# A change to a kernel

A Trainium2 kernel in Tile for eight cores. Each change is traced through the code before it is run; then its result is given, and at the end why.

## The inputs

From the reference program:

~~~python
kernel_name = 'mk_flamingo_gated_d1_seqx_r8_c86733'
~~~

The reference program's inputs, by name, type and shape, before any split over the cores:

~~~text
x: bfloat16 [32, 56, 128]
ctx_768: bfloat16 [32, 1500, 96]
g_xattn: bfloat16 [1]
g_ffn: bfloat16 [1]
L0_xattn_Wq: bfloat16 [128, 128]
L0_xattn_bq: bfloat16 [128]
L0_xattn_Wk: bfloat16 [96, 128]
L0_xattn_bk: bfloat16 [128]
L0_xattn_Wv: bfloat16 [96, 128]
L0_xattn_bv: bfloat16 [128]
L0_xattn_Wo: bfloat16 [128, 128]
L0_xattn_bo: bfloat16 [128]
L0_ffn_Wg: bfloat16 [128, 8]
L0_ffn_bg: bfloat16 [8]
L0_ffn_W1: bfloat16 [8, 128, 512]
L0_ffn_b1: bfloat16 [8, 512]
L0_ffn_W2: bfloat16 [8, 512, 128]
L0_ffn_b2: bfloat16 [8, 128]
~~~

## The kernel

This version passes the check below.

~~~python
import contextlib
import numpy as np
import concourse.bass as bass
import concourse.tile as tile
from concourse import mybir
BF = mybir.dt.bfloat16
F32 = mybir.dt.float32
I32 = mybir.dt.int32
ALU = mybir.AluOpType
ACT = mybir.ActivationFunctionType
AX = mybir.AxisListType
NB, NQ, KC, NCH, D, CD, E, HID = 4, 56, 125, 12, 128, 96, 8, 512
NG, N = 2, 112
EPS_LN = 1e-5
EPS_G = 1e-12
DEN_LO, DEN_HI = 1e-20, 1e30
def input_shard_spec():
    return {
        "x": (("core_a", "core_b", "hbm"), None, None),
        "ctx_768": (("core_a", "core_b", "hbm"), None, None),
    }
def kernel(tc, ins, outs):
    nc = tc.nc
    with contextlib.ExitStack() as st:
        _body(tc, nc, ins, outs[0], st)
def _body(tc, nc, ins, out, st):
    x, ctx = ins["x"], ins["ctx_768"]
    const = st.enter_context(tc.sbuf_pool(name="const", bufs=1))
    work = st.enter_context(tc.sbuf_pool(name="work", bufs=2))
    ppool = st.enter_context(tc.sbuf_pool(name="ppool", bufs=5))
    ps_s = st.enter_context(tc.psum_pool(name="ps_s", bufs=2))
    ps_a = st.enter_context(tc.psum_pool(name="ps_a", bufs=1))
    ps_m = st.enter_context(tc.psum_pool(name="ps_m", bufs=1))
    def s_tile():
        return ps_s.tile([128, 3, 512], F32, name="sps")
    def m_tile(dt=F32):
        return ps_m.tile([128, 512 if dt == F32 else 1024], dt, name="mps")
    def a_tile(dt=F32):
        return ps_a.tile([128, 512 if dt == F32 else 1024], dt, name="acc")
    def ld(name, shape, src, eng, dt=BF, slow=False):
        t = const.tile(shape, dt, name=name)
        eng.dma_start(out=t[:], in_=src, allow_slow_non_contiguous=slow)
        return t
    def row(v):
        return v.rearrange("(o p) -> o p", o=1)
    def col(v):
        return v.rearrange("(p o) -> p o", o=1)
    sp, aq = nc.sync, nc.scalar
    hp = np.arange(128) // 8
    m4 = (hp[:, None] % 4 == np.arange(4)[None]).astype(np.float32)
    m16 = (hp[:, None] == np.arange(16)[None]).astype(np.float32)
    s12 = np.zeros((128, 2), np.float32)
    s12[1:, 0] = 1.0
    s12[0, 1] = 1.0
    cst = nc.inline_tensor(np.concatenate([m4, s12, m16, m4 * np.float32(8 ** -0.5)], 1))
    def ctxsrc(b):
        return ctx[b].rearrange("(p c) d -> p c d", c=NCH)
    xs = [const.tile([N, D], BF, name=f"x{g}") for g in range(NG)]
    ctxs = [const.tile([KC, NCH, CD], BF, name=f"ctx{b}") for b in range(NB)]
    def ldx(g):
        sp.dma_start(out=xs[g][:], in_=x[2 * g:2 * g + 2, :, :].rearrange("b q d -> (b q) d"))
    ldx(0)
    sp.dma_start(out=ctxs[0][:, 0:6, :], in_=ctxsrc(0)[:, 0:6, :])
    wk = ld("wk", [CD, D], ins["L0_xattn_Wk"][:, :], aq)
    wq = ld("wq", [D, D], ins["L0_xattn_Wq"][:, :], aq)
    nc.scalar.preload_act_table(ACT.Exp)
    bq = ld("bq", [1, D], row(ins["L0_xattn_bq"]), sp)
    cf = ld("cf", [128, 26], cst[:], aq, dt=F32)
    sp.dma_start(out=ctxs[0][:, 6:12, :], in_=ctxsrc(0)[:, 6:12, :])
    wv = ld("wv", [CD, D], ins["L0_xattn_Wv"][:, :], sp)
    sp.dma_start(out=ctxs[1][:], in_=ctxsrc(1))
    ldx(1)
    x3 = ld("x3", [NQ, D], x[3, :, :], sp)
    gxf = const.tile([128, 2], BF, name="gxf")
    sp.dma_start(out=gxf[:, 0:1], in_=row(ins["g_xattn"]).to_broadcast([128, 1]), allow_slow_non_contiguous=True)
    sp.dma_start(out=gxf[:, 1:2], in_=row(ins["g_ffn"]).to_broadcast([128, 1]), allow_slow_non_contiguous=True)
    for b in (2, 3):
        sp.dma_start(out=ctxs[b][:], in_=ctxsrc(b))
    wo = ld("wo", [D, D], ins["L0_xattn_Wo"][:, :], sp)
    bv = ld("bv", [D, 1], col(ins["L0_xattn_bv"]), sp, slow=True)
    bo = ld("bo", [1, D], row(ins["L0_xattn_bo"]), sp)
    w1 = ld("w1", [D, E, HID], ins["L0_ffn_W1"].rearrange("e d h -> d e h"), sp)
    w1b = ld("w1b", [D, E, HID], ins["L0_ffn_W1"][:, 0, :].unsqueeze(0).to_broadcast([D, E, HID]), sp)
    w2 = ld("w2", [128, E, 4, D], ins["L0_ffn_W2"].rearrange("e (p j) d -> p e j d", j=4), sp)
    wg = ld("wg", [D, E], ins["L0_ffn_Wg"][:, :], sp)
    bg = ld("bg", [1, E], row(ins["L0_ffn_bg"]), sp)
    b2 = const.tile([128, E, D], BF, name="b2")
    nc.gpsimd.memset(b2[:], 0.0)
    sp.dma_start(out=b2[0:1, :, :], in_=ins["L0_ffn_b2"][:, :].unsqueeze(0))
    mask4, mask16, mask4s = cf[:, 0:4], cf[:, 6:22], cf[:, 22:26]
    wz = const.tile([128, 512], BF, name="wz")
    nc.vector.memset(wz[:], 0.0)
    ident = const.tile([128, 128], BF, name="ident")
    nc.gpsimd.memset(ident[:], 1.0)
    nc.gpsimd.affine_select(out=ident[:], in_=ident[:], compare_op=ALU.is_equal, fill=0.0, base=0,
                            pattern=[[-1, 128]], channel_multiplier=1)
    nhalf = const.tile([128, 1], F32, name="nhalf")
    nc.gpsimd.memset(nhalf[:], -0.5)
    ones = const.tile([128, 128], BF, name="ones")
    nc.gpsimd.memset(ones[:], 1.0)
    ee = const.tile([128, 8], F32, name="ee")
    nc.gpsimd.memset(ee[:], float(np.e))
    kT = [const.tile([128, NCH, KC], BF, name=f"kT{b}") for b in range(NB)]
    vv = [const.tile([KC, NCH, D], BF, name=f"v{b}") for b in range(NB)]
    def layernorm(src, tag):
        fin = layernorm_a(src, tag)
        return fin()
    def layernorm_a(src, tag, n=N):
        stt = work.tile([n, 6], F32, name=f"bst{tag}")
        mv = work.tile([n, 2], F32, name=f"mv{tag}")
        rs = work.tile([n, 1], F32, name=f"rs{tag}")
        xn = work.tile([n, D], BF, name=f"xn{tag}")
        nc.vector.bn_stats(stt[:], src[:])
        nc.vector.bn_aggr(mv[:], stt[:])
        nc.vector.tensor_scalar(rs[:], mv[:, 1:2], EPS_LN, None, op0=ALU.add)
        nc.gpsimd.tensor_tensor(rs[:], rs[:], nhalf[:n, :], op=ALU.pow)
        def fin():
            nc.vector.tensor_scalar(xn[:], src[:], mv[:, 0:1], rs[:], op0=ALU.subtract, op1=ALU.mult)
            return xn
        return fin
    OT = [const.tile([128, N], BF, name=f"OT{g}") for g in range(NG)]
    qbd, qx, qp, qt = {}, {}, {}, {}
    def queries_a(g, new=m_tile):
        tp = new(BF)
        nc.tensor.transpose(tp[:, 0:N], qx[g][:], ident[:N, :N])
        qx[g] = work.tile([128, N], BF, name=f"xnTa{g}")
        nc.vector.tensor_copy(qx[g][:], tp[:, 0:N])
    def queries_b(g, new=m_tile):
        q = qt[g] = new()
        nc.tensor.matmul(q[:, 0:N], lhsT=bq[:], rhs=ones[0:1, 0:N], start=True, stop=False)
        nc.tensor.matmul(q[:, 0:N], lhsT=wq[:], rhs=qx[g][:], start=False, stop=True)
        qp[g] = q[:, 0:N]
    def blockdiag(b, eng):
        qb = const.tile([128, 4, NQ], BF, name=f"qbd{b}")
        o = NQ * (b % 2)
        eng.tensor_tensor(qb[:], qp[b // 2][:, o:o + NQ].unsqueeze(1).to_broadcast([128, 4, NQ]),
                          mask4s.unsqueeze(2).to_broadcast([128, 4, NQ]), op=ALU.mult)
        qbd[b] = qb[:].rearrange("p h n -> p (h n)")
    def keep_q(g):
        q = const.tile([128, N], F32, name=f"qs{g}")
        nc.vector.tensor_copy(q[:], qp[g])
        qp[g] = q[:]
    cTs = {}
    def kv_piece(b, kind, c0, c1, tile=None, act=False, also=None):
        n = c1 - c0
        if b not in cTs:
            cTs[b] = work.tile([CD, NCH, KC], BF, name="cT")
        cT = cTs[b]
        copy = nc.scalar.copy if act else nc.vector.tensor_copy
        if kind == "T":
            full = m_tile()[:, :] if tile is None else tile
            tp = full.bitcast(BF)
            tpv = tp[:, 0:128 * n].rearrange("p (c k) -> p c k", c=n)
            for c in range(n):
                nc.tensor.transpose(tpv[:CD, c, 0:KC], ctxs[b][:, c0 + c, :], ident[:KC, :KC])
            if also:
                also[0](full[:, 384:512])
            copy(cT[:, c0:c1, :], tpv[:CD, :, 0:KC])
            if also:
                also[1]()
        elif kind == "K":
            kp = m_tile()[:, :] if tile is None else tile
            rhs = cT[:, c0:c1, :].rearrange("p c k -> p (c k)")
            if act or tile is not None:
                nc.tensor.matmul(kp[:, 0:KC * n], lhsT=wk[:], rhs=rhs, start=True, stop=True)
            else:
                for r in range(4):
                    nc.tensor.matmul(kp[32 * r:32 * r + 32, 0:KC * n], lhsT=wk[:, 32 * r:32 * r + 32], rhs=rhs,
                                     start=True, stop=True, tile_position=(0, 32 * r), skip_group_check=True)
            copy(kT[b][:, c0:c1, :].rearrange("p c k -> p (c k)"), kp[:, 0:KC * n])
        else:
            vp = m_tile() if tile is None else tile
            for c in range(n):
                for r in range(4):
                    hi = min(KC, 32 * r + 32)
                    nc.tensor.matmul(vp[32 * r:hi, c * D:(c + 1) * D], lhsT=cT[:, c0 + c, 32 * r:hi], rhs=wv[:],
                                     start=(c == 0), stop=(c == n - 1), tile_position=(0, 32 * r), skip_group_check=True)
            copy(vv[b][:, c0:c1, :].rearrange("p c d -> p (c d)"), vp[:KC, :])
    banks = [(pr, r) for pr in range(6) for r in range(4)]
    sq, pq = {}, {}
    accs = {}
    def QK(U):
        b, u = divmod(U, 8)
        t = s_tile()
        for cc in range(2):
            for i, (pr, r) in enumerate(banks[3 * u:3 * u + 3]):
                nc.tensor.matmul(t[:KC, i, 224 * cc:224 * cc + 224], lhsT=kT[b][32 * r:32 * r + 32, 2 * pr + cc, :],
                                 rhs=qbd[b][32 * r:32 * r + 32, :], start=(cc == 0), stop=(cc == 1),
                                 skip_group_check=True, tile_position=(32 * r, 0))
        sq[U] = t
    def EXP(U):
        p = ppool.tile([KC, 3, 448], BF, name="p")
        nc.scalar.activation(p[:], sq.pop(U)[:KC, :, 0:448], ACT.Exp)
        pq[U] = p
    def AV(b, pr):
        if pr == 0:
            accs[b] = a_tile()
        acc = accs[b]
        for part in range(2):
            for cc in range(2):
                c = 2 * pr + cc
                for r in range(4):
                    u, i = divmod(4 * pr + r, 3)
                    lhsT = vv[b][:, c, 32 * r:32 * r + 32] if part == 0 else ones[:KC, 0:32]
                    nc.tensor.matmul(acc[32 * r:32 * r + 32, 224 * part:224 * part + 224], lhsT=lhsT,
                                     rhs=pq[8 * b + u][:, i, 224 * cc:224 * cc + 224], start=(c == 0 and part == 0),
                                     stop=(c == NCH - 1), skip_group_check=True, tile_position=(0, 32 * r))
    flag = const.tile([128, 1], I32, name="flag")
    tms = {}
    sden = const.tile([128, NB, NQ], F32, name="sden")
    def post_a(b):
        acc = accs[b]
        tms[b] = work.tile([128, 2, 4, NQ], F32, name="tm")
        av = acc[:, 0:448].rearrange("p (s h q) -> p s h q", s=2, h=4)
        if b < NB - 1:
            nc.vector.tensor_tensor(tms[b][:], av, mask4.unsqueeze(1).unsqueeze(3).to_broadcast([128, 2, 4, NQ]), op=ALU.mult)
        else:
            for i in range(2):
                nc.vector.tensor_tensor(tms[b][:, i, :, :], av[:, i, :, :], mask4.unsqueeze(2).to_broadcast([128, 4, NQ]),
                                        op=ALU.mult)
    def post_b(b, step):
        tm = tms[b]
        o = OT[b // 2][:, NQ * (b % 2):NQ * (b % 2) + NQ]
        if step == 0:
            nc.vector.tensor_reduce(sden[:, b, :], tm[:, 1, :, :].rearrange("p h q -> p q h"), axis=AX.X, op=ALU.add)
        elif step == 1:
            rc = work.tile([128, NQ], F32, name="rc")
            nc.vector.reciprocal(rc[:], sden[:, b, :])
            tms[b, 1] = rc
            rd = work.tile([128, 2, NQ], F32, name="rd")
            nc.gpsimd.tensor_tensor(rd[:], tm[:, 0, 0:2, :], tm[:, 0, 2:4, :], op=ALU.add)
            nc.gpsimd.tensor_tensor(rd[:, 0, :], rd[:, 0, :], rd[:, 1, :], op=ALU.add)
            tms[b, 2] = rd
        else:
            nc.vector.tensor_tensor(o, tms[b, 2][:, 0, :], tms[b, 1][:], op=ALU.mult)
    mm = const.tile([128, 4], F32, name="mm")
    def range_part(i, lo, hi):
        sd = sden[:, lo:hi, :].rearrange("p b q -> p (b q)")
        nc.vector.tensor_reduce(mm[:, i:i + 1], sd, axis=AX.X, op=ALU.min)
        nc.vector.tensor_reduce(mm[:, 2 + i:3 + i], sd, axis=AX.X, op=ALU.max)
    def range_check():
        nok = work.tile([128, 4], BF, name="nok")
        nc.vector.tensor_scalar(mm[:, 0:2], mm[:, 0:2], DEN_LO, None, op0=ALU.is_ge)
        nc.vector.tensor_scalar(mm[:, 2:4], mm[:, 2:4], DEN_HI, None, op0=ALU.is_le)
        nc.vector.tensor_scalar(nok[:], mm[:], -1.0, 1.0, op0=ALU.mult, op1=ALU.add)
        bp = m_tile()
        nc.tensor.matmul(bp[:, 0:4], lhsT=ones[:], rhs=nok[:], start=True, stop=True)
        nb = work.tile([128, 1], F32, name="nb")
        nc.vector.tensor_reduce(nb[:], bp[:, 0:4], axis=AX.X, op=ALU.max)
        nc.vector.tensor_scalar(flag[:], nb[:], 0.5, None, op0=ALU.is_ge)
    def exact_attention():
        for b in range(NB):
            acc = m_tile()
            for r in range(4):
                for hf in range(2):
                    t = s_tile()
                    for i in range(3):
                        nc.tensor.matmul(t[:N, i, 0:500], lhsT=qbd[b][32 * r:32 * r + 32, N * hf:N * hf + N],
                                         rhs=kT[b][32 * r:32 * r + 32, 4 * i:4 * i + 4, :].rearrange("p c k -> p (c k)"),
                                         start=True, stop=True, tile_position=(32 * r, 0))
                    nm = work.tile([N, 1], F32, name="nm")
                    nc.vector.tensor_reduce(nm[:], t[:N, :, 0:500], axis=AX.XY, op=ALU.max, negate=True)
                    p = work.tile([N, 3, 500], BF, name="pe")
                    sm = work.tile([N, 1], F32, name="sme")
                    nc.scalar.activation(p[:], t[:N, :, 0:500], ACT.Exp, bias=nm[:], accum_out=sm[:])
                    nc.vector.reciprocal(sm[:], sm[:])
                    nc.vector.tensor_scalar(p[:], p[:], sm[:], None, op0=ALU.mult)
                    tp = s_tile()[:].rearrange("p a b -> p (a b)").bitcast(BF).rearrange("p (a b) -> p a b", a=3)
                    pf = p[:].rearrange("p a k -> p (a k)")
                    for c in range(NCH):
                        nc.tensor.transpose(tp[:KC, c // 4, N * (c % 4):N * (c % 4) + N], pf[:, KC * c:KC * c + KC],
                                            ident[:N, :N])
                    pT = work.tile([KC, 3, 4 * N], BF, name="pT")
                    nc.vector.tensor_copy(pT[:], tp[:KC, :, 0:4 * N])
                    for c in range(NCH):
                        nc.tensor.matmul(acc[32 * r:32 * r + 32, N * hf:N * hf + N], lhsT=vv[b][:, c, 32 * r:32 * r + 32],
                                         rhs=pT[:, c // 4, N * (c % 4):N * (c % 4) + N], start=(c == 0 and hf == 0),
                                         stop=(c == NCH - 1), skip_group_check=True, tile_position=(0, 32 * r))
            tm = work.tile([128, 4, NQ], F32, name="tme")
            nc.vector.tensor_tensor(tm[:], acc[:, 0:224].rearrange("p (h q) -> p h q", h=4),
                                    mask4.unsqueeze(2).to_broadcast([128, 4, NQ]), op=ALU.mult)
            o = OT[b // 2][:, NQ * (b % 2):NQ * (b % 2) + NQ]
            with nc.allow_low_precision("one nonzero term per sum"):
                nc.vector.tensor_reduce(o, tm[:].rearrange("p h q -> p q h"), axis=AX.X, op=ALU.add)
    tg = const.tile([128, 2], F32, name="tg")
    tgx, tgf = tg[:, 0:1], tg[:, 1:2]
    xb = {}
    def bv_rows():
        nc.gpsimd.tensor_copy(bvb[:], bv[:].to_broadcast([128, 128]))
    bvb = const.tile([128, 128], BF, name="bvb")
    def residual_bias():
        bps = qt[1][:, 128:128 + D]
        nc.tensor.matmul(bps, lhsT=bvb[:], rhs=wo[:], start=True, stop=False)
        nc.tensor.matmul(bps, lhsT=ones[0:1, :], rhs=bo[:], start=False, stop=True)
        btg = const.tile([128, D], F32, name="btg")
        nc.vector.tensor_scalar(btg[:], bps, tgx, None, op0=ALU.mult)
        for g in range(NG):
            xb[g] = const.tile([N, D], F32, name=f"xb{g}")
            nc.gpsimd.tensor_tensor(xb[g][:], xs[g][:], btg[:N, :], op=ALU.add)
        xb[3] = const.tile([NQ, D], F32, name="xb3")
        nc.gpsimd.tensor_tensor(xb[3][:], x3[:], btg[:NQ, :], op=ALU.add)
    def w1_prep(e0, e1):
        for e in range(e0, e1):
            nc.gpsimd.tensor_tensor(w1[:, e, :], w1[:, e, :], w1b[:, e, :], op=ALU.subtract)
        if e1 == E:
            sp.dma_start(out=w1[0:1, :, :], in_=ins["L0_ffn_b1"][:, :].unsqueeze(0))
    S = [dict() for _ in range(NG)]
    H = {2: {}, 3: {}}
    def half_norm(b):
        ap = m_tile()
        o = NQ * (b - 2)
        nc.tensor.matmul(ap[:NQ, 0:D], lhsT=OT[1][:, o:o + NQ], rhs=wo[:], start=True, stop=True)
        x2 = work.tile([NQ, D], F32, name=f"x2h{b}")
        res = xb[1][0:NQ, :] if b == 2 else xb[3][:]
        nc.vector.scalar_tensor_tensor(x2[:], ap[:NQ, 0:D], tgx[:NQ, :], res, op0=ALU.mult, op1=ALU.add)
        H[b]["xn"] = layernorm_a(x2, f"h{b}", NQ)
    def half_fin(b):
        H[b]["xn"] = H[b]["xn"]()
    def half_transpose(b):
        xn = H[b]["xn"]
        o = NQ * (b - 2)
        tp = m_tile(BF)
        nc.tensor.transpose(tp[:, 0:NQ], xn[:], ident[:NQ, :NQ])
        nc.vector.tensor_scalar(S[1]["xf"][:, o:o + NQ], tp[:, 0:NQ], cf[:, 4:5], cf[:, 5:6], op0=ALU.mult, op1=ALU.add)
        nc.vector.tensor_copy(S[1]["xg"][:, o:o + NQ], tp[:, 0:NQ])
    def half_up(b, t, j0, j1, bank):
        o = NQ * (b - 2)
        for i in range(j0, j1):
            e, jj = divmod(i, 4)
            j = i - j0
            nc.tensor.matmul(t[:, bank + j // 8, (j % 8) * NQ:(j % 8) * NQ + NQ], lhsT=w1[:, e, jj:HID:4],
                             rhs=S[1]["xf"][:, o:o + NQ], start=True, stop=True)
    def half_gelu(b, t, j0, j1, bank):
        o = NQ * (b - 2)
        a = (j1 - j0) // 8
        nc.scalar.activation(S[1]["h"][:, j0:j1, o:o + NQ].rearrange("p (a i) n -> p a i n", a=a),
                             t[:, bank:bank + a, 0:8 * NQ].rearrange("p a (i n) -> p a i n", n=NQ), ACT.Gelu_apprx_tanh)
    def joint_x2():
        ap = m_tile()
        nc.tensor.matmul(ap[:N, 0:D], lhsT=OT[1][:], rhs=wo[:], start=True, stop=True)
        nc.vector.scalar_tensor_tensor(S[1]["x2"][:], ap[:N, 0:D], tgx[:N, :], xb[1][:], op0=ALU.mult, op1=ALU.add)
        S[1]["y"] = S[1]["x2"]
    def ffn_norm(g):
        ap = m_tile()[:, 0:D]
        ffn_norm_a(g, ap)
        ffn_norm_b(g)
    def ffn_norm_a(g, ap):
        S[g]["ap"] = ap
        nc.tensor.matmul(ap[:N, 0:D], lhsT=OT[g][:], rhs=wo[:], start=True, stop=True)
    def ffn_norm_b(g):
        s = S[g]
        x2, ap = s["x2"], s["ap"]
        nc.vector.scalar_tensor_tensor(x2[:], ap[:N, 0:D], tgx[:N, :], xb[g][:], op0=ALU.mult, op1=ALU.add)
        s["xn"], s["y"] = layernorm_a(x2, f"f{g}"), x2
    def ffn_transpose(g):
        ffn_fin(g)
        ffn_transpose_a(g, m_tile()[:, 0:D])
        ffn_transpose_b(g)
    def ffn_fin(g):
        S[g]["xn"] = S[g]["xn"]()
    def ffn_transpose_a(g, t):
        S[g]["tp"] = t.bitcast(BF)
        nc.tensor.transpose(S[g]["tp"][:, 0:N], S[g]["xn"][:], ident[:N, :N])
    def ffn_transpose_b(g):
        s = S[g]
        tp = s["tp"]
        nc.vector.tensor_scalar(s["xf"][:], tp[:, 0:N], cf[:, 4:5], cf[:, 5:6], op0=ALU.mult, op1=ALU.add)
        nc.vector.tensor_copy(s["xg"][:], tp[:, 0:N])
    def ffn_gate(g):
        s = S[g]
        gp = m_tile()
        nc.tensor.matmul(gp[:N, 0:8], lhsT=s["xg"][:], rhs=wg[:], start=True, stop=False, skip_group_check=True)
        nc.tensor.matmul(gp[:N, 0:8], lhsT=ones[0:1, 0:N], rhs=bg[:], start=False, stop=True, skip_group_check=True)
        w = lambda nm, k=8: work.tile([N, k], F32, name=f"{nm}{g}")
        mx, mk, ex, em, sm, dn = w("mx"), w("mk"), w("ex"), w("em"), w("sm", 2), w("dn", 1)
        L = gp[:N, 0:8]
        nc.vector.max(mx[:], L)
        nc.vector.tensor_scalar(ex[:], L, mx[:, 0:1], None, op0=ALU.subtract)
        nc.gpsimd.tensor_tensor(ex[:], ee[:N, :], ex[:], op=ALU.pow)
        nc.vector.tensor_scalar(mk[:], L, mx[:, 1:2], None, op0=ALU.is_ge)
        s["gt"] = ex, em, mk, sm, dn
    def ffn_gate_b(g):
        s = S[g]
        ex, em, mk, sm, dn = s["gt"]
        nc.vector.tensor_tensor(em[:], ex[:], mk[:], op=ALU.mult)
        nc.vector.tensor_reduce(sm[:, 0:1], ex[:], axis=AX.X, op=ALU.add)
        nc.vector.tensor_reduce(sm[:, 1:2], em[:], axis=AX.X, op=ALU.add)
        nc.vector.scalar_tensor_tensor(dn[:], sm[:, 0:1], EPS_G, sm[:, 1:2], op0=ALU.mult, op1=ALU.max)
        nc.vector.reciprocal(dn[:], dn[:])
        gg = s["gg"]
        nc.vector.tensor_scalar(gg[:], em[:], dn[:], tgf[:N, :], op0=ALU.mult, op1=ALU.mult)
    ups = {}
    def ffn_up(g, k, t=None):
        s = S[g]
        lo, hi = 12 * k, min(32, 12 * k + 12)
        t = t or s_tile()
        for i in range(lo, hi):
            e, jj = divmod(i, 4)
            j = i - lo
            nc.tensor.matmul(t[:, j // 4, (j % 4) * N:(j % 4) * N + N], lhsT=w1[:, e, jj:HID:4], rhs=s["xf"][:],
                             start=True, stop=True)
        ups[g, k] = t
    def ffn_gelu(g, k):
        s, t = S[g], ups[g, k]
        lo, hi = 12 * k, min(32, 12 * k + 12)
        a = (hi - lo) // 4
        nc.scalar.activation(s["h"][:, lo:hi, :].rearrange("p (a i) n -> p a (i n)", a=a), t[:, 0:a, 0:4 * N], ACT.Gelu_apprx_tanh)
    def ffn_down(g, e, act=False, last=False, bank=None):
        s = S[g]
        ep = bank if bank is not None else m_tile() if e % 2 else a_tile()
        nc.tensor.matmul(ep[:N, 0:D], lhsT=ones[:, 0:N], rhs=b2[:, e, :], start=True, stop=False)
        for jj in range(4):
            nc.tensor.matmul(ep[:N, 0:D], lhsT=s["h"][:, 4 * e + jj, :], rhs=w2[:, e, jj, :], start=False, stop=(jj == 3))
        dst = s["yo"] if last else s["y"][:]
        if act:
            t = work.tile([N, D], F32, name="tmpd", bufs=3)
            nc.scalar.activation(t[:], ep[:N, 0:D], ACT.Identity, scale=s["gg"][:, e:e + 1])
            nc.gpsimd.tensor_tensor(dst, t[:], s["y"][:], op=ALU.add)
        else:
            nc.vector.scalar_tensor_tensor(dst, ep[:N, 0:D], s["gg"][:, e:e + 1], s["y"][:], op0=ALU.mult, op1=ALU.add)
    yo = const.tile([N, NG, D], BF, name="yo")
    every = const.tile([N, 8, NG * D], BF, name="every")
    for g in range(NG):
        S[g]["h"] = const.tile([128, 32, N], BF, name=f"h{g}")
        S[g]["x2"] = const.tile([N, D], F32, name=f"x2{g}")
        S[g]["xf"] = const.tile([128, N], BF, name=f"xf{g}")
        S[g]["xg"] = const.tile([128, N], BF, name=f"xg{g}")
        S[g]["gg"] = const.tile([N, 8], F32, name=f"gg{g}")
        S[g]["yo"] = yo[:, g, :]
    def gather():
        with tc.collective(replica_groups=[list(range(8))], shared_outs=[every[:]], sems=1) as cc:
            (recv,) = cc.sems
            inc = cc.remote_dma_broadcast_einops(every[:], yo[:].rearrange("p g d -> p (g d)"), remote_sem=recv,
                                                 repeat="R p f -> S p R f")
            cc.wait_inc(recv, inc, acquire=[every[:]])
        ob = out.rearrange("(r b) q d -> r b q d", r=8)
        for g in range(NG):
            (sp if g else aq).dma_start(out=ob[:, 2 * g:2 * g + 2, :, :].rearrange("r b q d -> (b q) r d"),
                                        in_=every[:, :, D * g:D * g + D])
    kv = {
        0: "0V0-4a 0K10-12", 1: "0V4-8", 2: "0V8-12", 3: "1T0-6", 4: "1K0-4", 5: "1T6-12", 6: "1K4-8", 7: "1V0-4",
        8: "1V4-8", 9: "1K8-12", 10: "1V8-12", 11: "2T0-6", 12: "2K0-4", 13: "2T6-12", 14: "2K4-8", 15: "2V0-4",
        16: "2V4-8", 17: "2K8-12", 18: "2V8-12", 19: "3T0-6", 20: "3K0-4", 21: "3T6-12", 22: "3K4-8", 23: "3V0-4",
        24: "3K8-12", 25: "3V4-8", 26: "3V8-12",
    }
    extra = {
        "3T0-6": (lambda t: ffn_norm_a(0, t), lambda: ffn_norm_b(0)),
        "3T6-12": (lambda t: ffn_transpose_a(0, t), lambda: ffn_transpose_b(0)),
    }
    fill = {U: [] for U in range(32)}
    def at(U, f, *a):
        fill[U].append(lambda: f(*a))
    def lnq_a():
        qx[1] = layernorm_a(xs[1], "a1")
    def lnq_b():
        qx[1] = qx[1]()
    at(2, lnq_a)
    at(3, lnq_b)
    at(4, queries_a, 1)
    at(12, queries_b, 1)
    at(12, keep_q, 1)
    at(10, bv_rows)
    at(12, residual_bias)
    at(29, range_part, 0, 0, 3)
    for U, ks in kv.items():
        for k in ks.split():
            lo, hi = k[2:].rstrip("a").split("-")
            fill[U] += [lambda k=k, lo=int(lo), hi=int(hi): kv_piece(
                int(k[0]), k[1], lo, hi, tile=a_tile()[:] if k[-1] == "a" else None, also=extra.get(k))]
    at(2, nc.scalar.activation, tg[:], gxf[:], ACT.Tanh)
    for b in range(3):
        for i in range(3):
            at(8 * b + 8 + i, post_b, b, i)
    for b in range(3):
        at(8 * b + 7, post_a, b)
    at(12, blockdiag, 2, nc.gpsimd)
    at(12, blockdiag, 3, nc.gpsimd)
    at(13, w1_prep, 0, 4)
    at(18, w1_prep, 4, 8)
    at(20, ffn_fin, 0)
    at(27, ffn_gate, 0)
    at(28, half_norm, 2)
    at(29, ffn_gate_b, 0)
    at(29, half_fin, 2)
    at(30, half_transpose, 2)
    def dummy(t, n):
        for _ in range(n):
            nc.tensor.matmul(t, lhsT=wz[:, 0:128], rhs=wz[:], start=True, stop=True)
    def dummy_acc(b, n):
        for _ in range(n):
            nc.tensor.matmul(accs[b][:, 0:448], lhsT=wz[:, 0:128], rhs=wz[:, 0:448], start=False, stop=False,
                             skip_group_check=True)
    for U, b in ((1, 0),):
        fill[U] += [lambda b=b: dummy_acc(b, 1)]
    ET = mybir.EngineType
    with tc.manual_schedule(engines={ET.PE, ET.Activation, ET.DVE, ET.Pool}):
        t0, t1 = s_tile(), s_tile()
        dummy(t0[:, 2, :], 6)
        qx[0] = layernorm(xs[0], "a0")
        kv_piece(0, "T", 0, 2, tile=t0[:, 0, :], act=True)
        kv_piece(0, "T", 2, 6, act=True)
        queries_a(0, lambda dt: t0[:, 1, :].bitcast(dt))
        ka = a_tile()
        kv_piece(0, "K", 0, 2, tile=ka[:], act=True)
        queries_b(0, lambda: t1[:, 2, :])
        blockdiag(0, nc.vector)
        blockdiag(1, nc.vector)
        QK(0)
        kv_piece(0, "K", 2, 6, tile=t1[:, 1, :])
        kv_piece(0, "T", 6, 12)
        da = a_tile()
        dummy(da[:], 3)
        QK(1)
        kv_piece(0, "K", 6, 10)
        for U in range(32):
            EXP(U)
            if U + 2 < 32:
                QK(U + 2)
            if U % 4:
                AV(U // 8, 3 * (U % 8 // 4) + U % 4 - 1)
            if U == 31:
                post_a(3)
            for f in fill[U]:
                f()
            if U == 30:
                ffn_up(0, 0)
        ffn_up(0, 1)
        for i in range(3):
            post_b(3, i)
        ffn_gelu(0, 0)
        half_norm(3)
        ffn_gelu(0, 1)
        t = s_tile()
        ffn_up(0, 2, t)
        half_up(2, t, 0, 8, 2)
        ffn_down(0, 0)
        ffn_gelu(0, 2)
        half_gelu(2, t, 0, 8, 2)
        t = s_tile()
        half_up(2, t, 8, 32, 0)
        half_gelu(2, t, 8, 32, 0)
        half_fin(3)
        half_transpose(3)
        ta = s_tile()
        half_up(3, ta, 0, 16, 0)
        half_gelu(3, ta, 0, 16, 0)
        ffn_gate(1)
        tb = s_tile()
        half_up(3, tb, 16, 32, 0)
        half_gelu(3, tb, 16, 32, 0)
        ffn_down(0, 1)
        joint_x2()
        ffn_down(0, 2)
        ffn_down(0, 3)
        ffn_down(0, 4)
        range_part(1, 3, 4)
        range_check()
        ffn_down(0, 5)
        ffn_down(0, 6)
        ffn_down(0, 7, last=True)
        ffn_gate_b(1)
        ts = s_tile()
        for e in range(3):
            ffn_down(1, e, bank=ts[:, e, :])
        ffn_down(1, 3)
        ffn_down(1, 4)
        ts = s_tile()
        for e in range(5, 8):
            ffn_down(1, e, last=(e == E - 1), bank=ts[:, e - 5, :])
    unsafe = nc.values_load(flag[0:1, 0:1], min_val=0, max_val=1)
    with tc.If(unsafe > 0):
        exact_attention()
        for g in range(NG):
            ffn_norm(g)
            ffn_transpose(g)
            ffn_gate(g)
            ffn_gate_b(g)
            for k in range(3):
                ffn_up(g, k)
                ffn_gelu(g, k)
            for e in range(E):
                ffn_down(g, e, last=(e == E - 1))
    gather()
~~~

## The check

Each version is built for the chip and then run in the instruction-level simulator with its race detector on. The run must end, and the outputs must be finite and agree with the reference within bounds. A version can fail by a data race, a semaphore race, a deadlock, NaN or inf, wrong values, a read of memory that it has not written, or a refusal by the build. The simulator fills memory that was never written with NaN and refuses most reads of bytes that still belong to an earlier tile. Tile gives a tile its slot at its first write; tiles of one tag take their slots in the order in which the code first writes them, while other ready work may be reordered; a deadlock over slots is found when the kernel is built.

## Change 1, to the kernel above

~~~diff
--- before.py
+++ after.py
@@ -167,7 +167,11 @@
                 for r in range(4):
                     nc.tensor.matmul(kp[32 * r:32 * r + 32, 0:KC * n], lhsT=wk[:, 32 * r:32 * r + 32], rhs=rhs,
                                      start=True, stop=True, tile_position=(0, 32 * r), skip_group_check=True)
+            if also:
+                also[0](kp[:, 500:512])
             copy(kT[b][:, c0:c1, :].rearrange("p c k -> p (c k)"), kp[:, 0:KC * n])
+            if also:
+                also[1]()
         else:
             vp = m_tile() if tile is None else tile
             for c in range(n):
@@ -238,16 +242,21 @@
         sd = sden[:, lo:hi, :].rearrange("p b q -> p (b q)")
         nc.vector.tensor_reduce(mm[:, i:i + 1], sd, axis=AX.X, op=ALU.min)
         nc.vector.tensor_reduce(mm[:, 2 + i:3 + i], sd, axis=AX.X, op=ALU.max)
-    def range_check():
-        nok = work.tile([128, 4], BF, name="nok")
-        nc.vector.tensor_scalar(mm[:, 0:2], mm[:, 0:2], DEN_LO, None, op0=ALU.is_ge)
-        nc.vector.tensor_scalar(mm[:, 2:4], mm[:, 2:4], DEN_HI, None, op0=ALU.is_le)
-        nc.vector.tensor_scalar(nok[:], mm[:], -1.0, 1.0, op0=ALU.mult, op1=ALU.add)
-        bp = m_tile()
-        nc.tensor.matmul(bp[:, 0:4], lhsT=ones[:], rhs=nok[:], start=True, stop=True)
-        nb = work.tile([128, 1], F32, name="nb")
-        nc.vector.tensor_reduce(nb[:], bp[:, 0:4], axis=AX.X, op=ALU.max)
-        nc.vector.tensor_scalar(flag[:], nb[:], 0.5, None, op0=ALU.is_ge)
+    nok = const.tile([128, 4], BF, name="nok")
+    nb = const.tile([128, 1], F32, name="nb")
+    def range_check(i):
+        if i == 0:
+            nc.vector.tensor_scalar(mm[:, 0:2], mm[:, 0:2], DEN_LO, None, op0=ALU.is_ge)
+            nc.vector.tensor_scalar(mm[:, 2:4], mm[:, 2:4], DEN_HI, None, op0=ALU.is_le)
+        elif i == 1:
+            nc.vector.tensor_scalar(nok[:], mm[:], -1.0, 1.0, op0=ALU.mult, op1=ALU.add)
+        elif i == 2:
+            S[0]["bp"] = m_tile()
+            nc.tensor.matmul(S[0]["bp"][:, 0:4], lhsT=ones[:], rhs=nok[:], start=True, stop=True)
+        elif i == 3:
+            nc.vector.tensor_reduce(nb[:], S[0]["bp"][:, 0:4], axis=AX.X, op=ALU.max)
+        else:
+            nc.vector.tensor_scalar(flag[:], nb[:], 0.5, None, op0=ALU.is_ge)
     def exact_attention():
         for b in range(NB):
             acc = m_tile()
@@ -292,6 +301,8 @@
         bps = qt[1][:, 128:128 + D]
         nc.tensor.matmul(bps, lhsT=bvb[:], rhs=wo[:], start=True, stop=False)
         nc.tensor.matmul(bps, lhsT=ones[0:1, :], rhs=bo[:], start=False, stop=True)
+    def residual_rows():
+        bps = qt[1][:, 128:128 + D]
         btg = const.tile([128, D], F32, name="btg")
         nc.vector.tensor_scalar(btg[:], bps, tgx, None, op0=ALU.mult)
         for g in range(NG):
@@ -321,8 +332,8 @@
         o = NQ * (b - 2)
         tp = m_tile(BF)
         nc.tensor.transpose(tp[:, 0:NQ], xn[:], ident[:NQ, :NQ])
+        nc.vector.tensor_copy(S[1]["xg"][:, o:o + NQ], tp[:, 0:NQ])
         nc.vector.tensor_scalar(S[1]["xf"][:, o:o + NQ], tp[:, 0:NQ], cf[:, 4:5], cf[:, 5:6], op0=ALU.mult, op1=ALU.add)
-        nc.vector.tensor_copy(S[1]["xg"][:, o:o + NQ], tp[:, 0:NQ])
     def half_up(b, t, j0, j1, bank):
         o = NQ * (b - 2)
         for i in range(j0, j1):
@@ -367,10 +378,16 @@
         nc.vector.tensor_scalar(s["xf"][:], tp[:, 0:N], cf[:, 4:5], cf[:, 5:6], op0=ALU.mult, op1=ALU.add)
         nc.vector.tensor_copy(s["xg"][:], tp[:, 0:N])
     def ffn_gate(g):
-        s = S[g]
-        gp = m_tile()
+        ffn_gate_mm(g, m_tile())
+        ffn_gate_a(g)
+    def ffn_gate_mm(g, gp):
+        s = S[g]
+        s["gp"] = gp
         nc.tensor.matmul(gp[:N, 0:8], lhsT=s["xg"][:], rhs=wg[:], start=True, stop=False, skip_group_check=True)
         nc.tensor.matmul(gp[:N, 0:8], lhsT=ones[0:1, 0:N], rhs=bg[:], start=False, stop=True, skip_group_check=True)
+    def ffn_gate_a(g):
+        s = S[g]
+        gp = s["gp"]
         w = lambda nm, k=8: work.tile([N, k], F32, name=f"{nm}{g}")
         mx, mk, ex, em, sm, dn = w("mx"), w("mk"), w("ex"), w("em"), w("sm", 2), w("dn", 1)
         L = gp[:N, 0:8]
@@ -379,16 +396,20 @@
         nc.gpsimd.tensor_tensor(ex[:], ee[:N, :], ex[:], op=ALU.pow)
         nc.vector.tensor_scalar(mk[:], L, mx[:, 1:2], None, op0=ALU.is_ge)
         s["gt"] = ex, em, mk, sm, dn
-    def ffn_gate_b(g):
+    def ffn_gate_b(g, i=None):
         s = S[g]
         ex, em, mk, sm, dn = s["gt"]
-        nc.vector.tensor_tensor(em[:], ex[:], mk[:], op=ALU.mult)
-        nc.vector.tensor_reduce(sm[:, 0:1], ex[:], axis=AX.X, op=ALU.add)
-        nc.vector.tensor_reduce(sm[:, 1:2], em[:], axis=AX.X, op=ALU.add)
-        nc.vector.scalar_tensor_tensor(dn[:], sm[:, 0:1], EPS_G, sm[:, 1:2], op0=ALU.mult, op1=ALU.max)
-        nc.vector.reciprocal(dn[:], dn[:])
-        gg = s["gg"]
-        nc.vector.tensor_scalar(gg[:], em[:], dn[:], tgf[:N, :], op0=ALU.mult, op1=ALU.mult)
+        if i in (None, 0):
+            nc.vector.tensor_tensor(em[:], ex[:], mk[:], op=ALU.mult)
+            nc.vector.tensor_reduce(sm[:, 0:1], ex[:], axis=AX.X, op=ALU.add)
+        if i in (None, 1):
+            nc.vector.tensor_reduce(sm[:, 1:2], em[:], axis=AX.X, op=ALU.add)
+        if i in (None, 2):
+            nc.vector.scalar_tensor_tensor(dn[:], sm[:, 0:1], EPS_G, sm[:, 1:2], op0=ALU.mult, op1=ALU.max)
+        if i in (None, 3):
+            nc.vector.reciprocal(dn[:], dn[:])
+        if i in (None, 4):
+            nc.vector.tensor_scalar(s["gg"][:], em[:], dn[:], tgf[:N, :], op0=ALU.mult, op1=ALU.mult)
     ups = {}
     def ffn_up(g, k, t=None):
         s = S[g]
@@ -406,11 +427,18 @@
         a = (hi - lo) // 4
         nc.scalar.activation(s["h"][:, lo:hi, :].rearrange("p (a i) n -> p a (i n)", a=a), t[:, 0:a, 0:4 * N], ACT.Gelu_apprx_tanh)
     def ffn_down(g, e, act=False, last=False, bank=None):
+        ffn_down_mm(g, e, bank)
+        ffn_down_acc(g, e, act, last)
+    def ffn_down_mm(g, e, bank=None):
         s = S[g]
         ep = bank if bank is not None else m_tile() if e % 2 else a_tile()
         nc.tensor.matmul(ep[:N, 0:D], lhsT=ones[:, 0:N], rhs=b2[:, e, :], start=True, stop=False)
         for jj in range(4):
             nc.tensor.matmul(ep[:N, 0:D], lhsT=s["h"][:, 4 * e + jj, :], rhs=w2[:, e, jj, :], start=False, stop=(jj == 3))
+        s["ep", e] = ep
+    def ffn_down_acc(g, e, act=False, last=False):
+        s = S[g]
+        ep = s["ep", e]
         dst = s["yo"] if last else s["y"][:]
         if act:
             t = work.tile([N, D], F32, name="tmpd", bufs=3)
@@ -446,6 +474,7 @@
     extra = {
         "3T0-6": (lambda t: ffn_norm_a(0, t), lambda: ffn_norm_b(0)),
         "3T6-12": (lambda t: ffn_transpose_a(0, t), lambda: ffn_transpose_b(0)),
+        "3K8-12": (lambda t: ffn_gate_mm(0, t), lambda: ffn_gate_a(0)),
     }
     fill = {U: [] for U in range(32)}
     def at(U, f, *a):
@@ -458,10 +487,11 @@
     at(3, lnq_b)
     at(4, queries_a, 1)
     at(12, queries_b, 1)
+    at(12, residual_bias)
     at(12, keep_q, 1)
+    at(12, residual_rows)
     at(10, bv_rows)
-    at(12, residual_bias)
-    at(29, range_part, 0, 0, 3)
+    at(30, range_part, 0, 0, 3)
     for U, ks in kv.items():
         for k in ks.split():
             lo, hi = k[2:].rstrip("a").split("-")
@@ -478,11 +508,10 @@
     at(13, w1_prep, 0, 4)
     at(18, w1_prep, 4, 8)
     at(20, ffn_fin, 0)
-    at(27, ffn_gate, 0)
-    at(28, half_norm, 2)
-    at(29, ffn_gate_b, 0)
-    at(29, half_fin, 2)
-    at(30, half_transpose, 2)
+    at(26, ffn_gate_b, 0)
+    at(27, half_norm, 2)
+    at(28, half_fin, 2)
+    at(29, half_transpose, 2)
     def dummy(t, n):
         for _ in range(n):
             nc.tensor.matmul(t, lhsT=wz[:, 0:128], rhs=wz[:], start=True, stop=True)
@@ -533,40 +562,52 @@
         t = s_tile()
         ffn_up(0, 2, t)
         half_up(2, t, 0, 8, 2)
-        ffn_down(0, 0)
         ffn_gelu(0, 2)
         half_gelu(2, t, 0, 8, 2)
+        ffn_down(0, 0)
+        ffn_down(0, 1)
         t = s_tile()
         half_up(2, t, 8, 32, 0)
         half_gelu(2, t, 8, 32, 0)
         half_fin(3)
         half_transpose(3)
+        ffn_gate_mm(1, m_tile())
         ta = s_tile()
         half_up(3, ta, 0, 16, 0)
         half_gelu(3, ta, 0, 16, 0)
-        ffn_gate(1)
+        ffn_gate_a(1)
+        ffn_down(0, 2)
+        ffn_down(0, 3)
         tb = s_tile()
         half_up(3, tb, 16, 32, 0)
         half_gelu(3, tb, 16, 32, 0)
-        ffn_down(0, 1)
+        range_part(1, 3, 4)
+        range_check(0)
         joint_x2()
-        ffn_down(0, 2)
-        ffn_down(0, 3)
+        range_check(1)
         ffn_down(0, 4)
-        range_part(1, 3, 4)
-        range_check()
         ffn_down(0, 5)
-        ffn_down(0, 6)
+        range_check(2)
+        ffn_gate_b(1, 0)
+        ffn_down_mm(0, 6)
+        range_check(3)
+        ffn_gate_b(1, 1)
+        range_check(4)
+        ffn_gate_b(1, 2)
+        ffn_down_acc(0, 6)
+        ffn_gate_b(1, 3)
         ffn_down(0, 7, last=True)
-        ffn_gate_b(1)
+        ffn_gate_b(1, 4)
         ts = s_tile()
         for e in range(3):
-            ffn_down(1, e, bank=ts[:, e, :])
-        ffn_down(1, 3)
-        ffn_down(1, 4)
-        ts = s_tile()
+            ffn_down_mm(1, e, bank=ts[:, e, :])
+        ffn_down_mm(1, 3)
+        ffn_down_mm(1, 4)
+        tt = s_tile()
         for e in range(5, 8):
-            ffn_down(1, e, last=(e == E - 1), bank=ts[:, e - 5, :])
+            ffn_down_mm(1, e, bank=tt[:, e - 5, :])
+        for e in range(E):
+            ffn_down_acc(1, e, last=(e == E - 1))
     unsafe = nc.values_load(flag[0:1, 0:1], min_val=0, max_val=1)
     with tc.If(unsafe > 0):
         exact_attention()
~~~

### Trace

1. Hunks in order.
- `kv_piece` "K": optional `also` on `kp[:, 500:512]`, in an `mps` tile.
- `range_check(i)`: five steps; `nok`/`nb` go to `const`; `bp` is kept in `S[0]["bp"]`.
- `residual_bias` is split into matmuls and `residual_rows`, both on `qt[1]`.
- `half_transpose`: two VectorE reads swap.
- `ffn_gate` becomes `_mm` and `_a`; `ffn_gate_b` takes a step; `ffn_down` becomes `_mm` and `_acc` through `s["ep", e]`.
- `extra` gains "3K8-12".
- Fill moves: `residual_bias` before `keep_q`; `range_part` 29→30; gate 27→24; `ffn_gate_b` 29→26; half steps 28/29/30→27/28/29.
- The tail is reordered; eight `ffn_down_mm(1, ..)` run before eight `ffn_down_acc`.

2. "K" with `also`. Only `3K8-12` (U=24) matches the new key. There n=4, so K fills columns 0..499 and the slice covers 500..511. `tile` is None and `act` is False, so four column tiles of 32 run, each with start and stop. Then the gate writes `gp[:N, 0:8]`, i.e. columns 500..507 of partitions 0..111. 508*4 = 2032 bytes lies within the 2048-byte bank. Does the gate's `start=True` spoil K's 500 columns? As the Trainium skill's PSUM page states, a first matmul clears written bits over the bank and quadrants, not the data. No K group adds afterwards, so the values survive. The gate's second matmul adds onto columns whose bits the first has just set. The gate's PE writes precede `copy(kT...)` in program order; Tile orders PE against VectorE in the bank.

3. Gate inputs at U=24. `S[0]["xg"]` is written by `ffn_transpose_b(0)` through `3T6-12` at U=21. `wg`, `bg` and `ones` are constants. `ffn_gate_a(0)` runs right after the copy and reads `gp` through `max`, the subtract and `is_ge`. The next `mps` tile is `3V4-8` at U=25, after all three, so the single slot is not taken early. `nc.vector.max` sees 8 columns, as before. GpSimd's `pow` takes only `ee` and `ex`, both SBUF.

4. `ffn_gate_b(0)` at U=26 reads `s["gt"]`, set at U=24, and `tgf`, from the Tanh at U=2. With `i=None` all five branches run in the old order. `gg` is ready long before `ffn_down_acc(0, 0)`.

5. `residual_bias`. List order at U=12: `queries_b(1)`, `residual_bias`, `keep_q(1)`, `residual_rows`, then kv `2K0-4`, then `blockdiag` 2 and 3. `bps` is `qt[1][:, 128:256]`, while `q` is columns 0..111 of the same bank. Is `q` damaged before `keep_q` reads it? Its group ended with `stop=True`; the new start clears bits only, and columns 0..111 are not written. `bvb` was written at U=10. `residual_rows` redefines `bps` and reads it before `2K0-4` opens the next `mps` tile. `blockdiag` gets `qp[1]` as the SBUF copy, so GpSimd does not touch PSUM.

6. Half steps. `post_b(2, i)` runs at 24, 25, 26, so `OT[1][:, 0:56]` is complete at U=26. `half_norm(2)` at U=27 reads it with `xb[1]` from U=12. Its `mps` tile is read at once by `scalar_tensor_tensor`. kv ends at U=26, so U=27..29 hold no kv tile. `half_fin(2)` at 28 follows the `pow` queued at 27; `half_transpose(2)` at 29 follows that. Swapping `xg` and `xf` swaps two readers of `tp` with disjoint outputs.

7. Range check. `sden` for b=0..2 is written at 8, 16 and 24; `range_part(0, 0, 3)` at U=30 fills `mm` columns 0 and 2. In the tail `range_part(1, 3, 4)` fills 1 and 3 after `post_b(3, 0)`, then `range_check(0)` compares all four in place. `range_check(1)` writes `nok`, step 2 multiplies, step 3 reduces to `nb`, step 4 writes `flag` before `values_load`. `S` is defined before any call.

8. `mps` tail, one slot. From `half_transpose(3)` on, the sequence is: `half_transpose(3)` tp; gate(1) `gp`, last read in `ffn_gate_a(1)`; `ffn_down(0, 3)`; `joint_x2`; `ffn_down(0, 5)`; `bp`; `ffn_down(0, 7)`; `ffn_down_mm(1, 3)`. Does an old tile have a read after the next one's first write? Between `ffn_gate_mm(1, m_tile())` and `ffn_gate_a(1)` only `ta` is used, from `sps`. Between `range_check(2)` and `range_check(3)` stands `ffn_down_mm(0, 6)`, which is even and takes `acc`. Every other one is consumed within its own call. `ffn_down(0, 1)` also takes `mps`, ahead of `half_transpose(3)`, and accumulates at once.

9. `acc` tail, one slot. `accs[3]` is last read by `post_a(3)` at U=31, after `AV(3, 5)`. Then e = 0, 2, 4, 6 of g=0. `ffn_down_acc(0, 6)` precedes `ffn_down_mm(1, 4)`, whose tile then lives until its accumulation with no later `acc` on the main path. In the conditional branch further tiles come only after all these reads.

10. `sps` tail, two slots: `ffn_up(0,0)`, `ffn_up(0,1)`, `t`, `t`, `ta`, `tb`, `ts`, `tt`. `ta` waits for the first `t`, read by `ffn_gelu(0, 2)` and `half_gelu(2, t, 0, 8, 2)` earlier; `tb` waits for the second `t`; `ts` for `ta`'s gelu; `tt` for `tb`'s gelu. All those reads stand earlier in the code. At the end `ts` and `tt` are both live, with tiles 3 in `mps` and 4 in `acc`: 3+1+1+3 = 8 separate banks for eight pending sums. Each bank has one group, and PSUM totals 6+1+1 = 8 banks as before.

11. Data order in the tail. `ffn_down(0, 0..2)` needs `h` 0..11 from `ffn_gelu(0, 0)`; e=3..5 uses the second gelu; e=6,7 the third, all earlier. `ffn_gate_mm(1)` needs both halves of `xg`: U=29 and `half_transpose(3)`. The g=1 matmuls follow the last `half_gelu(3, tb, ...)`. `S[1]["y"]` is set by `joint_x2` before `ffn_down_acc(1, 0)`. The `gg` of g=1 is finished by `ffn_gate_b(1, 4)`, whose predecessors 0..3 appear in order. The accumulations run e=0..7 with `last` at 7, writing `yo`.

12. Fallback. `ffn_gate(g)` calls both parts with a new `mps` tile; `ffn_gate_b(g)` runs all steps; `ffn_down` stores and reads the same key at once. `s["gt"]` and `s["ep", e]` are overwritten before use. The second `work` tiles per gate name fit bufs=2.

13. Weighing. No read lacks its writer, no slot is wanted while a later read remains, and no operand changes memory kind. The riskiest new access is the gate in `kp[:, 500:512]`, closed by `kp[:, 0:KC * n]` ending at 500 and K's groups being complete. Next is the eight-way delayed accumulation, closed by the distinct banks `ts`, `mps`, `acc` and `tt`. The forecast is a pass.

Verdict before the run: it passes the check (chance of passing: 91 in 100).

### Result

The version passed the check.

## Why change 1 passed

A near version deadlocked:

~~~text
concourse.bass_interp.DeadlockException: Deadlock detected!
Tile mps_729 (needed by I-730, InstMatmult from kernel.py::168) is waiting for a slot of tag 'mps' (without tag= or offset=, a tile's tag is its name) of pool 'ps_m' (bufs=1); all of that tag's slots are held by mps_722.
If the tiles on a line above must be live at the same time, raise bufs= for their tag or give some of them another tag.
Core 0, ins I-731, InstMatmult from kernel.py::168 deadlocked waiting for instruction I-730, InstMatmult from kernel.py::168 to start in instruction I-731
[cut]
~~~

From that version to this one:

~~~diff
--- before.py
+++ after.py
@@ -490,5 +490,5 @@
     at(12, residual_bias)
     at(12, keep_q, 1)
-    at(13, residual_rows)
+    at(12, residual_rows)
     at(10, bv_rows)
     at(30, range_part, 0, 0, 3)
~~~

The place most likely to break was the tile behind `qt[1]`. `queries_b(1)` opens it under tag `mps`, whose pool `ps_m` has `bufs=1`. `residual_bias` adds columns 128..255 to it, and `residual_rows` reads them. The next `mps` tile is the `2K0-4` piece, also at U=12. `at(12, residual_rows)` stands before the `kv.items()` loop, so in `fill[12]` the read comes before that piece's first matmul. The slot is then freed by instructions earlier in the fixed engine order.

The near version differs only in `at(13, residual_rows)`. That puts the last read of `qt[1]` after `2K0-4` in VectorE's order. The K matmul waits for the slot, K's VectorE copy waits for the matmul, and `residual_rows` stands behind that copy under `tc.manual_schedule`. The message fits: `mps_729`, needed by I-730, waits for the one slot held by `mps_722`, and `kernel.py::168` is the column-tiled K matmul. The message names neither piece, but the one line that differs settles both: between its two places only `2K0-4` opens an `mps` tile, so `mps_729` is that tile and `mps_722` is `qt[1]`'s.

The rule, from the message and the code's `bufs=1`: with one slot and a fixed engine order, the last read of a tile must not stand on its engine behind work that waits for the next first write of its tag.

The trace in hindsight. The forecast was right, and step 5 decided it: `residual_rows` "reads it before `2K0-4` opens the next `mps` tile", the order that the near version broke. Step 8 is false where it says "Every other one is consumed within its own call": the tile of `ffn_down_mm(1, 3)` is read only by the later `ffn_down_acc(1, 3)`. That is harmless, as no main-path `mps` tile follows, and step 10 counts it among the tiles that stay live. The pass settles, for the checker, the gate's columns 500..507 beside K's 0..499 (step 2) and the eight pending sums (step 10). How a chip behaves is not run.

To carry over. When a change splits a PSUM producer from its reader in a one-slot tag under a manual schedule, list the fill order for that step and check that the last read stands before the next tile's first write.
